# A change to a kernel

A Trainium2 kernel in Tile. Each change is traced through the code before it is run; then its result is given, and at the end why.

## The inputs

The reference program's inputs, by name, type and shape:

~~~text
L0_attn_a_x: float32 [8, 512, 128]
L0_attn_a_time_maa_x: float32 [128]
L0_attn_a_time_maa_w: float32 [128]
L0_attn_a_time_maa_k: float32 [128]
L0_attn_a_time_maa_v: float32 [128]
L0_attn_a_time_maa_r: float32 [128]
L0_attn_a_time_maa_g: float32 [128]
L0_attn_a_time_maa_w1: float32 [128, 160]
L0_attn_a_time_maa_w2: float32 [5, 32, 128]
L0_attn_a_time_decay: float32 [128]
L0_attn_a_time_decay_w1: float32 [128, 64]
L0_attn_a_time_decay_w2: float32 [64, 128]
L0_attn_a_time_faaaa: float32 [16, 8]
L0_attn_a_W_r: float32 [128, 128]
L0_attn_a_W_k: float32 [128, 128]
L0_attn_a_W_v: float32 [128, 128]
L0_attn_a_W_g: float32 [128, 128]
L0_attn_a_W_o: float32 [128, 128]
L0_attn_a_ln_gamma: float32 [128]
L0_attn_a_ln_beta: float32 [128]
L0_attn_b_Wq: float32 [128, 128]
L0_attn_b_Wk: float32 [128, 128]
L0_attn_b_Wv: float32 [128, 128]
L0_attn_b_Wo: float32 [128, 128]
L0_attn_b_Wqp: float32 [128, 128]
L0_attn_b_Wkp: float32 [128, 128]
L0_attn_b_lambda_raw: float32 [16]
L0_ffn_router_w: float32 [8, 128]
L0_ffn_w1: float32 [8, 256, 128]
L0_ffn_w2: float32 [8, 128, 256]
~~~

## The kernel

This version passes the check below.

~~~python
import math
from contextlib import ExitStack
import concourse.bass as bass
import concourse.tile as tile
from concourse import mybir
from concourse._compat import with_exitstack
FP = mybir.dt.float32
FR = mybir.dt.float32r
BF = mybir.dt.bfloat16
U32 = mybir.dt.uint32
AF = mybir.ActivationFunctionType
ALU = mybir.AluOpType
AX = mybir.AxisListType
PSUM = bass.MemoryType.PSUM
B, T, C = 8, 512, 128
H, K = 16, 8
NT = T // 128
E, F = 8, 256
LN_EPS = 1e-5
GN_EPS = 1e-5 * 8**2
AMP_EPS = 1e-6
SCALE = 1.0 / math.sqrt(K)
PI = 3.1415925
MASKED = -1e30
LOWEST = -3e38
ROUND = 2.0**23
TRIG, LOGS, GELU = "silu_and_others", "natural_log_exp_and_others", "gelu_and_others"
PAIR = 2
TILES = PAIR * T * 2 // 128 + E - 1
COLS = dict(ident=128, tie=64, mean=128, iota=TILES + 1, which=2, reset=E * PAIR * NT)
MIX_COLS = dict(sel=64, block=128, center=128, pmean=128)
BF_COLS = dict(mask=T, before=128, ones=128)
def columns(table):
    at, n = {}, 0
    for name, w in table.items():
        at[name] = slice(n, n + w)
        n += w
    return at, n
@with_exitstack
def hybrid_layer_kernel(
    ctx: ExitStack,
    tc: tile.TileContext,
    x: bass.AP,
    vecs: bass.AP,
    maa_w1: bass.AP,
    maa_w2: bass.AP,
    dec_w1: bass.AP,
    dec_w2: bass.AP,
    w_rkvgo: bass.AP,
    w_attn: bass.AP,
    w_ao: bass.AP,
    router: bass.AP,
    experts: bass.AP,
    consts: bass.AP,
    mix_consts: bass.AP,
    bf_consts: bass.AP,
    out: bass.AP,
    qk_dram: bass.AP,
    mv_dram: bass.AP,
    av_dram: bass.AP,
    xs0_dram: bass.AP,
    xs1_dram: bass.AP,
    ys0_dram: bass.AP,
    ys1_dram: bass.AP,
):
    nc = tc.nc
    xs_dram, ys_dram = (xs0_dram, xs1_dram), (ys0_dram, ys1_dram)
    V, G, A, PE, SP = nc.vector, nc.gpsimd, nc.scalar, nc.tensor, nc.sync
    cp = ctx.enter_context(tc.tile_pool(name="const", bufs=1))
    me = ctx.enter_context(tc.tile_pool(name="moe", bufs=1))
    at = ctx.enter_context(tc.tile_pool(name="feat", bufs=1))
    pe_ = ctx.enter_context(tc.tile_pool(name="pe", bufs=3, space=PSUM))
    def const(name, shape, src=None, dtype=FP, eng=None, pool=None):
        t = (pool or cp).tile(shape, dtype, tag=name, name=name)
        if src is not None:
            (eng or SP).dma_start(t, src)
        return t
    def bank(name, pool=None, tag="e"):
        return (pool or pe_).tile([128, T], FP, tag=tag, name=name)
    xb = [cp.tile([128, NT, C], FP, tag=f"x{b}", name=f"x{b}") for b in range(B)]
    def load_x(b):
        SP.dma_start(xb[b], x[b].rearrange("(t p) c -> p t c", p=128))
    load_x(0)
    cols, n_cols = columns(COLS)
    cst = const("cst", [128, n_cols], consts, eng=A)
    ident, head_mean = cst[:, cols["ident"]], cst[:, cols["mean"]]
    vec = const("vec", [128, 11], vecs, eng=A)
    maa_x, maa_f, decay, u = vec[:, 0:1], vec[:, 1:6], vec[:, 6:7], vec[:, 7:8]
    gamma, beta, lam_c = vec[:, 8:9], vec[:, 9:10], vec[:, 10:11]
    rwt = const("rwt", [128, E], router)
    wv = const("wv", [128, C], w_attn[:, 4 * C : 5 * C])
    wao = const("wao", [128, C], w_ao)
    bcols, n_bcols = columns(BF_COLS)
    in_bf = const("in_bf", [128, n_bcols], dtype=BF)
    def filled(name, shape, value):
        t = const(name, shape)
        G.memset(t, value)
        return t
    neg_half = filled("neg_half", [128, NT], -0.5)
    euler = filled("euler", [128, PAIR * NT], math.e)
    ones = filled("ones", [128, 1], 1.0)
    amp_eps = filled("amp_eps", [128, 1], AMP_EPS)
    gn_eps = filled("gn_eps", [128, 1], GN_EPS)
    wah = const("wah", [128, 4 * C], dtype=FR)
    wal = const("wal", [128, 4 * C], dtype=FR)
    with tc.tile_pool(name="parts", bufs=1) as pp:
        wa = const("wa", [128, 4 * C], w_attn[:, 0 : 4 * C], pool=pp)
        V.tensor_copy(wah, wa)
        V.tensor_tensor(wal, wa, wah.bitcast(FP), ALU.subtract)
        fb = const("fb", [128, n_bcols], bf_consts, pool=pp)
        V.tensor_copy(in_bf, fb)
        zero = const("zero", [128, C], pool=pp)
        G.memset(zero, 0.0)
        for i in range(2):
            SP.dma_start(
                xs_dram[i].rearrange("(j p) c -> p j c", p=128), zero.unsqueeze(1).to_broadcast([128, TILES, C])
            )
    visit = dict(table=None, load=None, acts=[])
    def follows(ins, before):
        tc.add_manual_dep(
            ins, before.name,
            mybir.DependencyInfo(mybir.DependencyClass.NoSync, mybir.DependencyReason.DATA),
            reason="activation tables",
        )
    def act(table, *args, **kw):
        if table != visit["table"]:
            load = A.preload_act_table_set(table).ins
            for ins in [visit["load"]] * (visit["load"] is not None) + visit["acts"]:
                follows(load, ins)
            visit.update(table=table, load=load, acts=[])
        ins = A.activation(*args, **kw).ins
        follows(ins, visit["load"])
        visit["acts"].append(ins)
    act(GELU, lam_c, lam_c, AF.Tanh)
    G.tensor_scalar(lam_c, lam_c, -0.25, None, ALU.mult)
    G.tensor_scalar(gamma, gamma, -0.25, None, ALU.mult)
    G.tensor_scalar(beta, beta, 0.5, None, ALU.mult)
    def normalized(b, pool, tag="xn", bufs=1):
        def tile_(name, shape, bufs=1):
            return pool.tile([128, NT, *shape], FP, tag=tag + name, name=tag + name, bufs=bufs)
        st, mv, rs, xn = tile_("st", [6]), tile_("mv", [2]), tile_("rs", []), tile_("", [C], bufs)
        for t in range(NT):
            V.bn_stats(st[:, t, :], xb[b][:, t, :])
        for t in range(NT):
            V.bn_aggr(mv[:, t, :], st[:, t, :])
        G.tensor_scalar(rs, mv[:, :, 1], LN_EPS, None, ALU.add)
        G.tensor_tensor(rs, rs, neg_half, ALU.pow)
        for t in range(NT):
            V.tensor_scalar(
                xn[:, t, :], xb[b][:, t, :], mv[:, t, 0:1], rs[:, t : t + 1], ALU.subtract, ALU.mult
            )
        return xn
    def transposed(xn, p):
        for t in range(NT):
            PE.transpose(p[:, t * 128 : (t + 1) * 128], xn[:, t, :], ident)
        return p
    def product(p, wh, wl, xh, xl):
        PE.matmul(p, wh, xh, start=True, stop=False)
        PE.matmul(p, wh, xl, start=False, stop=False)
        PE.matmul(p, wl, xh, start=False, stop=True)
    def run(*lists):
        n = max(map(len, lists), default=0)
        done = [0] * len(lists)
        for i in range(n):
            for k, steps in enumerate(lists):
                while done[k] * n < (i + 1) * len(steps):
                    steps[done[k]]()
                    done[k] += 1
    def last_of_pool():
        return next(
            i for i in reversed(nc.cur_bb.bb.instructions)
            if i.engine == mybir.EngineType.Pool and "Tensor" in type(i).__name__
        )
    group_of = [0]
    def moe(bs, last):
        turn = group_of[0] % 2
        group_of[0] += 1
        xs, ys = xs_dram[turn], ys_dram[turn]
        TT = NT * len(bs)
        n_tiles = TT * 2 + E - 1
        w = {"xn": []}
        def small(name, shape, dtype=FP, bufs=1):
            return me.tile([128, *shape], dtype, tag=f"{name}{len(shape)}", name=name, bufs=bufs)
        lg = small("lg", [PAIR * NT, E], bufs=2)[:, 0:TT]
        def norm(k):
            xn = normalized(bs[k], me, "xg", 2)
            w["xn"].append(xn)
            xnt = me.tile([128, T], FP, tag="xgt", name="xgt")
            A.copy(xnt, transposed(xn, bank("pt")))
            pl = bank("pl")
            for t in range(NT):
                PE.matmul(
                    pl[:, t * E : (t + 1) * E], xnt[:, t * 128 : (t + 1) * 128], rwt, start=True, stop=True
                )
            V.tensor_copy(lg[:, k * NT : (k + 1) * NT], pl[:, : NT * E].rearrange("p (t e) -> p t e", e=E))
        def rank():
            other = lg.unsqueeze(2).to_broadcast([128, TT, E, E])
            own = lg.unsqueeze(3).to_broadcast([128, TT, E, E])
            front = small("front", [PAIR * NT, E, E], BF)[:, 0:TT]
            level = small("level", [PAIR * NT, E, E], BF)[:, 0:TT]
            V.tensor_tensor(level, other, own, ALU.is_equal)
            V.tensor_tensor(front, other, own, ALU.is_gt)
            flat = level.rearrange("p t e f -> p t (e f)")
            G.tensor_tensor(flat, flat, cst[:, cols["tie"]].unsqueeze(1).to_broadcast([128, TT, E * E]), ALU.mult)
            G.tensor_tensor(front, front, level, ALU.add)
            ahead = small("ahead", [PAIR * NT, E])[:, 0:TT]
            V.tensor_reduce(ahead, front, AX.X, ALU.add)
            w["sel"] = sel = small("sel", [2, PAIR * NT, E])[:, :, 0:TT]
            V.tensor_tensor(
                sel, ahead.unsqueeze(1).to_broadcast([128, 2, TT, E]),
                cst[:, cols["which"]].unsqueeze(2).unsqueeze(3).to_broadcast([128, 2, TT, E]), ALU.is_equal,
            )
            w["m"] = m = small("m", [E, PAIR * NT], BF)[:, :, 0:TT]
            V.tensor_tensor(m.rearrange("p e t -> p t e"), sel[:, 0], sel[:, 1], ALU.add)
        def place():
            sel, m = w["sel"], w["m"]
            p = bank("pp")
            before, total = (
                p[:, i * E * TT : (i + 1) * E * TT].rearrange("p (e t) -> p e t", e=E) for i in range(2)
            )
            PE.matmul(before, in_bf[:, bcols["before"]], m, start=True, stop=True)
            PE.matmul(total, in_bf[:, bcols["ones"]], m, start=True, stop=True)
            sums = small("sums", [E, PAIR * NT])[:, :, 0:TT]
            reset = cst[:, cols["reset"]].rearrange("p (e t) -> p e t", e=E)[:, :, 0:TT]
            V.tensor_copy(sums, total)
            incl = small("incl", [E, PAIR * NT])[:, :, 0:TT]
            for e in range(E):
                V.tensor_tensor_scan(incl[:, e, :], reset[:, e, :], sums[:, e, :], 0.0, ALU.mult, ALU.add)
            ends = small("ends", [3, E])
            V.tensor_scalar(ends[:, 0], incl[:, :, TT - 1], 1.0 / 128, 63.5 / 128, ALU.mult, ALU.add)
            V.tensor_scalar(ends[:, 0], ends[:, 0], ROUND, ROUND, ALU.add, ALU.subtract)
            V.tensor_tensor_scan(
                ends[:, 1], ones.to_broadcast([128, E]), ends[:, 0], 0.0, ALU.mult, ALU.add
            )
            V.tensor_tensor(ends[:, 2], ends[:, 1], ends[:, 0], ALU.subtract)
            V.tensor_tensor(incl, incl, sums, ALU.subtract)
            V.scalar_tensor_tensor(
                incl, ends[:, 2].unsqueeze(2).to_broadcast([128, E, TT]), 128.0, incl, ALU.mult, ALU.add
            )
            V.tensor_tensor(incl, incl, before, ALU.add)
            own = small("own", [2, PAIR * NT, E])[:, :, 0:TT]
            slot = incl.rearrange("p e t -> p t e").unsqueeze(1).to_broadcast([128, 2, TT, E])
            V.tensor_tensor(own, sel, slot, ALU.mult)
            at_ = small("at", [2, PAIR * NT])[:, :, 0:TT]
            V.tensor_reduce(at_, own, AX.X, ALU.add)
            w["slot"] = slots = small("slots", [2, PAIR * NT], U32, bufs=2)[:, :, 0:TT]
            V.tensor_copy(slots, at_)
            of = small("of", [TILES, E])[0:1, 0:n_tiles]
            V.tensor_tensor(
                of, ends[0:1, 1].unsqueeze(1).to_broadcast([1, n_tiles, E]),
                cst[0:1, cols["iota"]][:, 0:n_tiles].unsqueeze(2).to_broadcast([1, n_tiles, E]), ALU.is_le,
            )
            tile_of = small("tile_of", [TILES])[0:1, 0:n_tiles]
            V.tensor_reduce(tile_of, of, AX.X, ALU.add)
            w["expert"] = expert = small("expert", [TILES], U32, bufs=2)[0:1, 0:n_tiles]
            V.tensor_scalar(expert, tile_of, E - 1.0, None, ALU.min)
        def weigh():
            sel = w["sel"]
            own = small("own", [2, PAIR * NT, E])[:, :, 0:TT]
            V.tensor_tensor(own, sel, lg.unsqueeze(1).to_broadcast([128, 2, TT, E]), ALU.mult)
            w["gate"] = g = small("gate", [2, PAIR * NT], bufs=2)[:, :, 0:TT]
            V.tensor_reduce(g, own, AX.X, ALU.add)
            d = small("d", [PAIR * NT])[:, 0:TT]
            V.tensor_tensor(d, g[:, 1], g[:, 0], ALU.subtract)
            G.tensor_tensor(d, euler[:, 0:TT], d, ALU.pow)
            V.tensor_scalar(g[:, 0], d, 1.0, None, ALU.add)
            V.reciprocal(g[:, 0], g[:, 0])
            V.tensor_tensor(g[:, 1], d, g[:, 0], ALU.mult)
        def scatter(k, t, i):
            q = k * NT + t
            with tc.issue_after(last_of_pool()):
                ins = G.indirect_dma_start(
                    xs, bass.IndirectOffsetOnAxis(ap=w["slot"][:, i, q : q + 1], axis=0), w["xn"][k][:, t, :], None,
                    bounds_check=n_tiles * 128 - 1,
                ).ins
            key = f"slots of {bs[0]} {last}"
            tc.declare_no_dep(ins, group=key, reason="other slots")
            tc.add_to_no_dep_group(key, ins)
        def fetch(p):
            js = range(2 * p, min(2 * p + 2, n_tiles))
            if p % 2 == 0:
                n = min(4, n_tiles - 2 * p)
                xt = me.tile([128, 4, C], FP, tag="xs", name="xs", bufs=2)
                SP.dma_start(xt[:, 0:n], xs[256 * p : 256 * p + 128 * n].rearrange("(j p) c -> p j c", p=128))
                w["xt", p // 2] = xt, n
            w["wt", p] = []
            for j in js:
                e = SP.value_load(w["expert"][0:1, j : j + 1], min_val=0, max_val=E - 1)
                wt_ = me.tile([128, 2 * F], FP, tag="wt", name="wt", bufs=6)
                SP.dma_start(wt_, experts[bass.ds(e * 128, 128), :])
                w["wt", p].append(wt_)
        def up(p):
            if p % 2 == 0:
                xt, n = w["xt", p // 2]
                px = bank("px")
                for j in range(n):
                    PE.transpose(px[:, j * 128 : (j + 1) * 128], xt[:, j, :], ident)
                w["xT"] = me.tile([128, 4 * C], FP, tag="xT", name="xT", bufs=2)
                A.copy(w["xT"][:, 0 : n * 128], px[:, 0 : n * 128])
            ws = w["wt", p]
            ph = bank("ph")
            for j in range(len(ws)):
                s = (2 * (p % 2) + j) * 128
                for i in range(2):
                    r = (2 * j + i) * 128
                    PE.matmul(
                        ph[:, r : r + 128], ws[j][:, i * 128 : (i + 1) * 128], w["xT"][:, s : s + 128],
                        start=True, stop=True,
                    )
            w["h", p] = h = me.tile([128, T], FP, tag="h", name="h", bufs=3)
            act(GELU, h[:, 0 : len(ws) * 256], ph[:, 0 : len(ws) * 256], AF.Gelu)
        def down(p):
            h, ws = w.pop(("h", p)), w.pop(("wt", p))
            if p % 2 == 0:
                w["py"] = bank("py")
            py = w["py"]
            for j in range(len(ws)):
                s = (2 * (p % 2) + j) * 128
                for i in range(2):
                    r = (2 * j + i) * 128
                    PE.matmul(
                        py[:, s : s + 128], h[:, r : r + 128], ws[j][:, F + i * 128 : F + (i + 1) * 128],
                        start=(i == 0), stop=(i == 1),
                    )
            if p % 2 or p == n_pairs - 1:
                c = p // 2
                n = min(4, n_tiles - 4 * c)
                yb = me.tile([128, 4, C], FP, tag="yb", name="yb", bufs=2)
                A.copy(yb[:, 0:n].rearrange("p j c -> p (j c)"), py[:, 0 : n * 128])
                SP.dma_start(ys[4 * c * 128 : (4 * c + n) * 128].rearrange("(j p) c -> p j c", p=128), yb[:, 0:n])
        def collect(k, t, i):
            b, q = bs[k], k * NT + t
            yg = me.tile([128, C], FP, tag="yg", name="yg", bufs=6)
            with tc.issue_after(last_of_pool()):
                G.indirect_dma_start(
                    yg, None, ys, bass.IndirectOffsetOnAxis(ap=w["slot"][:, i, q : q + 1], axis=0),
                    bounds_check=n_tiles * 128 - 1,
                )
            V.scalar_tensor_tensor(
                xb[b][:, t, :], yg, w["gate"][:, i, q : q + 1], xb[b][:, t, :], ALU.mult, ALU.add
            )
            if last and t == NT - 1 and i == 1:
                SP.dma_start(out[b].rearrange("(t p) c -> p t c", p=128), xb[b])
        n_pairs = -(-n_tiles // 2)
        ks = range(len(bs))
        sort = [lambda k=k: norm(k) for k in ks] + [rank, place, weigh]
        each = [(k, t, i) for k in ks for t in range(NT) for i in range(2)]
        scatters = [lambda a=a: scatter(*a) for a in each]
        def tiles(lo, hi):
            lo, hi = (min(3 * i, n_pairs) for i in (lo, hi))
            def step(p):
                if p == lo:
                    fetch(p)
                if p < hi:
                    up(p)
                if p > lo:
                    down(p - 1)
                if p + 1 < hi:
                    fetch(p + 1)
            return [lambda p=p: step(p) for p in range(lo, hi + 1)]
        return sort, scatters, tiles, [lambda a=a: collect(*a) for a in each]
    class Group:
        def __init__(self, bs, last):
            self.sort, self.scatters, self.tiles, self.collects = moe(bs, last)
    def features(b):
        w = {}
        def norm():
            xn = normalized(b, at)
            p = transposed(xn, bank("pt"))
            w["xnt"] = xnt = at.tile([128, T], FP, tag="xnt", name="xnt")
            A.copy(xnt, p)
            w["xh"] = at.tile([128, T], FR, tag="xh", name="xh")
            A.copy(w["xh"], p)
            w["xl"] = at.tile([128, T], FR, tag="xl", name="xl")
            V.tensor_tensor(w["xl"], xnt, w["xh"].bitcast(FP), ALU.subtract)
        def projected(i):
            p = bank("pj")
            s = slice(i * C, (i + 1) * C)
            product(p, wah[:, s], wal[:, s], w["xh"], w["xl"])
            return p
        def wide(tag):
            return at.tile([128, 2, T], FP, tag=tag, name=tag)
        def part(f, full, times=1.0):
            hi = at.tile([128, 2, T], FR, tag="hi", name="hi")
            G.tensor_scalar(hi, full, times, 1.0, ALU.mult, ALU.mult)
            lo = at.tile([128, 2, T], FR, tag="lo", name="lo")
            V.scalar_tensor_tensor(lo, full, times, hi.bitcast(FP), ALU.mult, ALU.subtract)
            for i, src in enumerate((hi, lo)):
                r = 24 * i + 8 * f
                for side in range(2):
                    SP.dma_start(
                        qk_dram[b, side, r : r + 8].rearrange("d h t -> h d t"), src[:, side, :].bitcast(FP)
                    )
        def raws():
            w["raw"], w["y"] = wide("t1"), wide("t2")
            for i in range(2):
                p = projected(i)
                A.copy(w["raw"][:, i, :], p)
                A.activation(w["y"][:, i, :], p, AF.Abs)
            part(0, w["raw"])
        def values():
            p = bank("pv")
            for t in range(NT):
                s = slice(t * 128, (t + 1) * 128)
                PE.matmul(p[:, s], w["xnt"][:, s], wv, start=True, stop=True)
            v = at.tile([128, T], FP, tag="v", name="v")
            A.copy(v, p)
            SP.dma_start(av_dram[b], v.rearrange("p (t c) -> p t c", c=C))
        def softplus():
            raw, y = w["raw"], w["y"]
            act(LOGS, y, y, AF.Exp, scale=-1.0)
            w["amp"], w["d"] = amp, d = wide("t3"), wide("t4")
            act(LOGS, amp, y, AF.Ln, bias=ones)
            V.tensor_scalar(d, y, 1.0, 1.0, ALU.add, ALU.subtract)
            G.tensor_tensor(d, y, d, ALU.subtract)
            V.scalar_tensor_tensor(d, raw, 0.0, d, ALU.max, ALU.add)
            V.tensor_tensor(amp, amp, d, ALU.add)
            A.activation(y, amp, AF.Square)
            w["p"] = []
            for i in range(2):
                p = bank("pq")
                PE.matmul(p, head_mean, y[:, i, :], start=True, stop=True)
                w["p"].append(p)
        def normed():
            y, amp, d = w["y"], w["amp"], w["d"]
            for i in range(2):
                act(LOGS, y[:, i, :], w["p"][i], AF.Ln, bias=amp_eps)
            act(LOGS, y, y, AF.Exp, scale=-0.5)
            A.activation(d, y, AF.Square)
            for i in range(2):
                V.scalar_tensor_tensor(d[:, i, :], w["p"][i], AMP_EPS, d[:, i, :], ALU.add, ALU.mult)
            V.scalar_tensor_tensor(y, d, 3.0, y, ALU.subtract, ALU.mult)
            for i, c in enumerate((lam_c, neg_half[:, 0:1])):
                V.scalar_tensor_tensor(amp[:, i, :], amp[:, i, :], c, y[:, i, :], ALU.mult, ALU.mult)
        def phases():
            th, sn, amp = wide("t1"), wide("t4"), w["amp"]
            for i in range(2):
                act(TRIG, th[:, i, :], projected(2 + i), AF.Tanh)
            act(TRIG, sn, th, AF.Sin, scale=PI)
            act(TRIG, th, th, AF.Sin, scale=PI / 2)
            V.tensor_tensor(sn, sn, amp, ALU.mult)
            part(2, sn)
            A.activation(th, th, AF.Square)
            V.scalar_tensor_tensor(th, th, 0.5, amp, ALU.subtract, ALU.mult)
            part(1, th, -2.0)
        return [norm, raws, values], [softplus, normed], [phases]
    firsts = [Group((2 * g, 2 * g + 1), False) for g in range(B // 2)]
    seconds = [Group(bs, True) for bs in ((0, 1), (2, 3), (4, 5), (6,), (7,))]
    none = ([], [], [])
    taken = [
        (firsts[0], 3, {4: (0, 2), 5: (2, 4)}, 6),
        (firsts[1], 5, {6: (0, 2), 7: (2, 4)}, 8),
        (firsts[2], 7, {8: (0, 2), 9: (2, 4)}, 10),
        (firsts[3], 9, {11: (0, 2), 13: (2, 4)}, 14),
        (seconds[0], 13, {15: (0, 2), 17: (2, 4)}, 18),
        (seconds[1], 17, {19: (0, 2), 21: (2, 4)}, 22),
        (seconds[2], 21, {23: (0, 4)}, 24),
        (seconds[3], 23, {}, None),
    ]
    def beside(turn):
        collects, sort, scatters, tiles_ = [], [], [], []
        for group, sorted_, of, collected in taken:
            if turn == collected:
                collects += group.collects
            if turn == sorted_:
                sort += group.sort
            if turn == sorted_ + 1:
                scatters += group.scatters
            if turn in of:
                tiles_ += group.tiles(*of[turn])
        return collects, sort, scatters, tiles_
    with (
        tc.tile_pool(name="rwc", bufs=1) as rc,
        tc.tile_pool(name="rw1", bufs=1) as rw,
        tc.tile_pool(name="rw2", bufs=2) as rw2,
        tc.tile_pool(name="pmm", bufs=4, space=PSUM) as mm,
        tc.tile_pool(name="pyt", bufs=1, space=PSUM) as py,
    ):
        mcols, n_mcols = columns(MIX_COLS)
        mst = const("mst", [128, n_mcols], mix_consts, eng=A, pool=rc)
        sel_j = mst[:, mcols["sel"]].rearrange("p (a m) -> p a m", a=2)
        block, center, pmean = (mst[:, mcols[n]] for n in ("block", "center", "pmean"))
        mw1 = const("mw1", [128, 160], maa_w1, eng=A, pool=rc)
        mw2a = const("mw2a", [128, C], maa_w2[0:128, :], eng=A, pool=rc)
        mw2b = const("mw2b", [32, C], maa_w2[128:160, :], eng=A, pool=rc)
        dw1 = const("dw1", [128, 64], dec_w1, eng=A, pool=rc)
        dw2 = const("dw2", [64, C], dec_w2, eng=A, pool=rc)
        wt = const("wt", [128, 5, C], w_rkvgo, eng=A, pool=rc)
        w_r, w_k, w_v, w_g, w_o = (wt[:, i, :] for i in range(5))
        for b in range(1, B):
            load_x(b)
        kept = {}
        def mix_inputs(b):
            w = {}
            def mbank(name):
                return bank(name, mm, "mm")
            def norm():
                xn = normalized(b, rw)
                xnt = rw2.tile([128, T + 1], FP, tag="xnt", name="xnt")
                G.memset(xnt[:, 0:1], 0.0)
                A.copy(xnt[:, 1 : T + 1], transposed(xn, mbank("pt")))
                w["xn"] = xnt[:, 1 : T + 1]
                w["xx"] = xx = rw.tile([128, T], FP, tag="xx", name="xx")
                G.tensor_tensor(xx, xnt[:, 0:T], w["xn"], ALU.subtract)
                w["xm"] = rw.tile([128, T], FP, tag="xm", name="xm")
                V.scalar_tensor_tensor(w["xm"], xx, maa_x, w["xn"], ALU.mult, ALU.add)
            def tanhs():
                pa = mbank("pa")
                PE.matmul(pa, mw1[:, 0:128], w["xm"], start=True, stop=True)
                w["ma"] = rw.tile([128, T], FP, tag="ma", name="ma")
                act(GELU, w["ma"], pa, AF.Tanh)
                pb = mbank("pb")
                PE.matmul(pb[0:32, :], mw1[:, 128:160], w["xm"], start=True, stop=True)
                w["mb"] = rw.tile([32, T], FP, tag="mb", name="mb")
                act(GELU, w["mb"], pb[0:32, :], AF.Tanh)
            def mixed(f):
                pf = mbank("pf")
                if f < 4:
                    s = slice(32 * f, 32 * f + 32)
                    PE.matmul(pf, mw2a[s, :], w["ma"][s, :], start=True, stop=True)
                else:
                    PE.matmul(pf, mw2b, w["mb"], start=True, stop=True)
                xf = rw.tile([128, T], FP, tag="xf", name="xf", bufs=3)
                V.scalar_tensor_tensor(xf, pf, maa_f[:, f : f + 1], w["xx"], ALU.add, ALU.mult)
                G.tensor_tensor(xf, xf, w["xn"], ALU.add)
                w[f] = xf
            def projected(f, weight):
                p = mbank("p")
                PE.matmul(p, weight, w[f], start=True, stop=True)
                return p
            def decays():
                pd = mbank("pd")
                PE.matmul(pd[0:64, :], dw1, w[0], start=True, stop=True)
                w["td"] = rw.tile([64, T], FP, tag="td", name="td")
                act(GELU, w["td"], pd[0:64, :], AF.Tanh)
            def kept_as(name, f, weight):
                p = projected(f, weight)
                w[name] = rw2.tile([128, T], FP, tag=name, name=name)
                A.copy(w[name], p)
            def values():
                kept_as("vt", 2, w_v)
                for m in range(4):
                    SP.dma_start(mv_dram[b, :, :, m].rearrange("h a t -> a h t"), w["vt"][32 * m : 32 * m + 32])
                w["vr"] = []
                src = mv_dram[b].rearrange("h a m t -> h (a m t)")
                for jp in range(K // 2):
                    vr = rw.tile([128, 2, T], FP, tag="vr", name="vr", bufs=5)
                    SP.dma_start(
                        vr.rearrange("p j t -> p (j t)"),
                        src[:, 2 * jp * T : (2 * jp + 2) * T].unsqueeze(1).to_broadcast([H, K, 2 * T]),
                    )
                    w["vr"].append(vr)
            def bonus():
                w["ruk"] = rw2.tile([128, T], FP, tag="ruk", name="ruk")
                V.scalar_tensor_tensor(w["ruk"], w["rt"], u, w["kt"], ALU.mult, ALU.mult)
            def gate():
                p = projected(4, w_g)
                w["g"] = rw2.tile([128, T], FP, tag="g", name="g")
                act(GELU, w["g"], p, AF.Tanh, scale=0.5)
                V.scalar_tensor_tensor(w["g"], w["g"], 1.0, p, ALU.add, ALU.mult)
            def exps():
                pw = mbank("pw")
                PE.matmul(pw, dw2, w["td"], start=True, stop=True)
                wd = rw2.tile([128, T], FP, tag="wd", name="wd")
                act(LOGS, wd, pw, AF.Exp, bias=decay)
                act(LOGS, wd, wd, AF.Exp, scale=-1.0)
                w["wd"] = wd
                kept[b] = w
            return [
                norm,
                tanhs,
                lambda: (mixed(0), mixed(2)),
                lambda: (decays(), mixed(1)),
                lambda: (values(), mixed(3)),
                lambda: (kept_as("kt", 1, w_k), mixed(4)),
                lambda: (kept_as("rt", 3, w_r), bonus(), gate()),
            ], [exps]
        def recur(b):
            w = kept[b]
            kvs = []
            def states(jp):
                if jp == 0:
                    w["yt"] = bank("yt", py, "yt")
                yt = w["yt"]
                kv = rw.tile([128, 2, T], FP, tag="kv", name="kv", bufs=3)
                V.tensor_tensor(kv, w["vr"][jp], w["kt"].unsqueeze(1).to_broadcast([128, 2, T]), ALU.mult)
                S = rw.tile([128, 2, T + 1], FP, tag="S", name="S", bufs=2)
                G.memset(S[:, :, 0:1], 0.0)
                for j in range(2):
                    V.tensor_tensor_scan(S[:, j, 1 : T + 1], w["wd"], kv[:, j, :], 0.0, ALU.mult, ALU.add)
                G.tensor_tensor(kv, S[:, :, 0:T], w["rt"].unsqueeze(1).to_broadcast([128, 2, T]), ALU.mult)
                kvs.append(kv)
                if jp % 2:
                    for m in range(4):
                        PE.matmul(
                            yt[32 * m : 32 * m + 32, :], sel_j[:, jp // 2, :], kvs[-2 + m // 2][:, m % 2, :],
                            start=(jp == 1), stop=(jp == 3),
                        )
            def centered():
                p = bank("pb", mm, "mm")
                PE.matmul(p, block, w["ruk"], start=True, stop=True)
                y = rw.tile([128, T], FP, tag="yn", name="y")
                V.tensor_tensor(y, p, w["vt"], ALU.mult)
                V.tensor_tensor(y, w["yt"], y, ALU.add)
                w["yc"] = yc = bank("yc", py, "yt")
                PE.matmul(yc, center, y, start=True, stop=True)
                sq = rw.tile([128, T], FP, tag="sq", name="sq")
                A.activation(sq, yc, AF.Square)
                w["p"] = bank("pv", mm, "mm")
                PE.matmul(w["p"], pmean, sq, start=True, stop=True)
            def normed():
                ri = rw.tile([128, T], FP, tag="sq", name="ri")
                act(LOGS, ri, w["p"], AF.Ln, bias=gn_eps)
                act(LOGS, ri, ri, AF.Exp, scale=-0.5)
                yn = rw.tile([128, T], FP, tag="yn", name="yn")
                A.activation(yn, ri, AF.Square)
                V.scalar_tensor_tensor(yn, w["p"], GN_EPS, yn, ALU.add, ALU.mult)
                V.scalar_tensor_tensor(ri, yn, 3.0, ri, ALU.subtract, ALU.mult)
                V.scalar_tensor_tensor(yn, w["yc"], gamma, ri, ALU.mult, ALU.mult)
                V.scalar_tensor_tensor(yn, yn, beta, w["g"], ALU.add, ALU.mult)
                po = bank("po", mm, "mm")
                for t in range(NT):
                    s = slice(t * 128, (t + 1) * 128)
                    PE.matmul(po[:, s], yn[:, s], w_o, start=True, stop=True)
                V.tensor_tensor(xb[b], po.rearrange("p (t c) -> p t c", c=C), xb[b], ALU.add)
            return [lambda jp=jp: states(jp) for jp in range(K // 2)] + [centered], [normed]
        for i in range(B + 1):
            r1 = mix_inputs(i) if i < B else ([], [])
            r2 = recur(i - 1) if 0 <= i - 1 < B else ([], [])
            p = features(i - 7) if 0 <= i - 7 < B else none
            collects, sort, scatters, tiles_ = beside(i)
            run(r1[0], collects + scatters + sort, r2[0], p[0])
            run(tiles_)
            run(r1[1] + p[1], r2[1])
            run(p[2])
    with (
        tc.tile_pool(name="atc", bufs=1) as ac,
        tc.tile_pool(name="at2", bufs=2) as at2,
        tc.tile_pool(name="ate", bufs=4) as ae,
        tc.tile_pool(name="ats", bufs=4, space=PSUM) as ps,
        tc.tile_pool(name="ato", bufs=1, space=PSUM) as po_,
    ):
        NB = 4
        qs = [ac.tile([128, 4, T], FR, tag=f"qs{i}", name=f"qs{i}") for i in range(NB)]
        ks = [ac.tile([128, 4, T], FR, tag=f"ks{i}", name=f"ks{i}") for i in range(NB)]
        for i in range(NB):
            V.tensor_copy(ks[i][96:98].rearrange("p h t -> p (h t)"), ones[96:98].to_broadcast([2, 4 * T]))
        va = ac.tile([128, NT, H, 32], FP, tag="va", name="va")
        G.memset(va, 0.0)
        G.memset(va[:, :, :, 8:9], 1.0)
        mask_of_query = in_bf[:, bcols["mask"]]
        def load_v(b):
            v = at2.tile([128, NT, C], FP, tag="v", name="v", bufs=1)
            SP.dma_start(v, av_dram[b])
            A.copy(va[:, :, :, 0:8].rearrange("p t h d -> p (t h) d"), v.rearrange("p t (h d) -> p (t h) d", d=K))
        def load(n):
            b, g = divmod(n, 4)
            hs = slice(4 * g, 4 * g + 4)
            q, k = qs[n % NB], ks[n % NB]
            for dst, side, src in (
                (q[0:48], 0, slice(0, 48)), (k[0:48], 1, slice(0, 48)), (k[48:96], 1, slice(0, 48)),
                (q[48:72], 0, slice(24, 48)), (q[72:96], 0, slice(0, 24)),
            ):
                SP.dma_start(dst.bitcast(FP), qk_dram[b, side, src, hs, :])
        def maxima(n):
            q, k = qs[n % NB], ks[n % NB]
            top = at2.tile([128, 4, NT], FP, tag="top", name="top", bufs=2)
            def block(h, ibs):
                sc = bank("sa", ps, "sc")
                for ib in ibs:
                    at0 = 256 if ib == 1 else 0
                    w = max(256, (ib + 1) * 128)
                    PE.matmul(
                        sc[:, at0 : at0 + w], q[0:96, h, ib * 128 : (ib + 1) * 128], k[0:96, h, 0:w],
                        start=True, stop=True,
                    )
                for ib in ibs:
                    at0 = 256 if ib == 1 else 0
                    w = (ib + 1) * 128
                    masked = at2.tile([128, T], BF, tag="masked", name="masked")
                    V.tensor_tensor_reduce(
                        masked[:, 0:w], sc[:, at0 : at0 + w], mask_of_query[:, T - w : T], 1.0, LOWEST,
                        ALU.add, ALU.max, top[:, h, ib : ib + 1],
                    )
            def end():
                p = bank("pm")
                PE.transpose(p[0:16, 0:128], top.rearrange("p h i -> p (h i)"), ident)
                m = at2.tile([16, 2, 128], FR, tag="m", name="m")
                A.mul(m[:, 0, :], p[0:16, 0:128], -1.0)
                V.scalar_tensor_tensor(
                    m[:, 1, :], p[0:16, 0:128], -1.0, m[:, 0, :].bitcast(FP), ALU.mult, ALU.subtract
                )
                for i in range(2):
                    SP.dma_start(
                        q[96 + i : 97 + i].rearrange("p h (i t) -> p (h i) t", i=NT).bitcast(FP),
                        m[:, i, :].bitcast(FP),
                    )
            return [(lambda h=h, ibs=ibs: block(h, ibs)) for h in range(4) for ibs in ((0, 1), (2,), (3,))], end
        ao_of = {}
        def attend(n):
            b, g = divmod(n, 4)
            q, k = qs[n % NB], ks[n % NB]
            po = bank("po", po_, "po")
            exs = {}
            def block(jb, hp):
                i0 = jb * 128
                n = T - i0
                ex = ae.tile([128, 2, T], FP, tag="ex", name="ex")
                d = 0 if n >= 256 else 128
                for a in range(2):
                    h = 2 * hp + a
                    sc = bank("sb", ps, "sc")
                    PE.matmul(
                        sc[:, 0 : n + d], k[0:98, h, i0 : i0 + 128], q[0:98, h, T - n - d : T], start=True, stop=True
                    )
                    act(LOGS, ex[:, a, 0:n], sc[:, d : d + n], AF.Exp, scale=SCALE)
                G.affine_select(
                    ex[:, :, 0:128], ex[:, :, 0:128], pattern=[[0, 2], [1, 128]], compare_op=ALU.is_ge, fill=0.0,
                    base=0, channel_multiplier=-1,
                )
                exs[jb, hp] = ex
            def mix(jb):
                i0 = jb * 128
                for h in range(4):
                    PE.matmul(
                        po[32 * h : 32 * h + 32, i0:T], va[:, jb, 4 * g + h, :], exs[jb, h // 2][:, h % 2, 0 : T - i0],
                        start=(jb == 0), stop=(jb == NT - 1),
                    )
            def end():
                os_ = at2.tile([128, T], FP, tag="os", name="os")
                A.copy(os_, po)
                pt = bank("pto")
                for t in range(NT):
                    PE.transpose(pt[:, t * 128 : (t + 1) * 128], os_[:, t * 128 : (t + 1) * 128], ident)
                pq = pt.rearrange("p (t h d) -> p (t h) d", t=NT, h=4)
                rec = at2.tile([128, NT * 4], FP, tag="rec", name="rec")
                V.reciprocal(rec, pq[:, :, 8])
                if g == 0:
                    ao_of[b] = at2.tile([128, NT, 4, 4 * K], FP, tag="ao", name="ao", bufs=1)
                ao = ao_of[b]
                V.tensor_tensor(
                    ao[:, :, g, :].rearrange("p t (h d) -> p t h d", d=K),
                    pt.rearrange("p (t h d) -> p t h d", t=NT, h=4)[:, :, :, 0:K],
                    rec.rearrange("p (t h) -> p t h", h=4).unsqueeze(3).to_broadcast([128, NT, 4, K]),
                    ALU.mult,
                )
                if g < 3:
                    return
                pa = bank("pa")
                for t in range(NT):
                    PE.transpose(
                        pa[:, t * 128 : (t + 1) * 128], ao[:, t, :, :].rearrange("p g d -> p (g d)"), ident
                    )
                aot = at2.tile([128, T], FP, tag="os", name="aot")
                A.copy(aot, pa)
                pw = bank("pw")
                for t in range(NT):
                    s = slice(t * 128, (t + 1) * 128)
                    PE.matmul(pw[:, s], aot[:, s], wao, start=True, stop=True)
                V.tensor_tensor(xb[b], pw.rearrange("p (t c) -> p t c", c=C), xb[b], ALU.add)
            return block, mix, end
        UNITS = 4 * B
        def tops(*units):
            steps = []
            for n in units:
                if n < UNITS:
                    blocks, end = maxima(n)
                    steps += blocks + [end]
            return steps
        load_v(0)
        for n in range(4):
            load(n)
        run(tops(0, 1))
        for i in range(B):
            p = features(i + 2) if i + 2 < B else none
            u = 4 * i
            for g in range(4):
                n = u + g
                half = g // 2
                if g % 2 == 0:
                    collects, sort, scatters, tiles_ = beside(B + 1 + 2 * i + half)
                    dmas = collects + scatters
                    m = len(dmas) // 2
                    beside_ = (
                        (dmas[:m], sort + (p[0] if half == 0 else [])), (dmas[m:], p[1] if half == 0 else [])
                    )
                if g == 0:
                    run(tiles_, tops(n + 2, n + 3))
                    if i > 0:
                        run(trig)
                    trig = p[2]
                    if i > 0:
                        load_v(i)
                block, mix, end = attend(n)
                steps = []
                for j in range(8):
                    jb, hp = divmod(j, 2)
                    steps.append(lambda jb=jb, hp=hp: block(jb, hp))
                    if j % 2 == 0 and j > 0:
                        steps.append(lambda jb=jb: mix(jb - 1))
                steps.append(lambda: mix(NT - 1))
                run(steps, tops(n + 3) if g in (1, 2) else [], *beside_[g % 2])
                end()
                if n + 4 < UNITS:
                    load(n + 4)
        for group in (seconds[3], seconds[4]):
            run(group.sort if group is seconds[4] else [])
            run(group.scatters if group is seconds[4] else [])
            run(group.tiles(0, 4))
            run(group.collects)
def _constants(np):
    def filled(table):
        at, n = columns(table)
        return at, np.zeros((128, n), np.float32)
    head = np.arange(128) // K
    same = (head[:, None] == head[None, :]).astype(np.float32)
    e, t, at = np.arange(E), np.arange(PAIR * NT), np.arange(128)
    cols, c = filled(COLS)
    c[:, cols["ident"]] = np.eye(128)
    c[:, cols["tie"]] = (e[None, :] < e[:, None]).astype(np.float32).reshape(1, 64)
    c[:, cols["mean"]] = same / K
    c[:, cols["iota"]] = np.arange(TILES + 1)
    c[:, cols["which"]] = np.arange(2)
    c[:, cols["reset"]] = np.broadcast_to(t > 0, (E, PAIR * NT)).reshape(1, -1)
    order = _order(np)
    phead = head[order]
    psame = (phead[:, None] == phead[None, :]).astype(np.float32)
    mcols, m = filled(MIX_COLS)
    sel = np.zeros((128, 2, 32), np.float32)
    for a in range(2):
        sel[at, a, 16 * a + head] = 1.0
    m[:, mcols["sel"]] = sel.reshape(128, 64)
    m[:, mcols["block"]] = head[:, None] == phead[None, :]
    m[:, mcols["center"]] = np.eye(128) - psame / K
    m[:, mcols["pmean"]] = psame / K
    bcols, f = filled(BF_COLS)
    mask = np.zeros((128, T), np.float32)
    mask[:, T - 128 :] = np.where(at[None, :] <= at[:, None], 0.0, MASKED)
    f[:, bcols["mask"]] = mask
    f[:, bcols["before"]] = at[:, None] < at[None, :]
    f[:, bcols["ones"]] = 1.0
    return c, m, f
def _order(np):
    order = np.zeros(C, np.int64)
    for h in range(H):
        for j in range(K):
            order[32 * (j % 4) + 16 * (j // 4) + h] = h * K + j
    return order
def kernel(**inputs):
    import numpy as np
    import concourse.bacc as bacc
    from concourse.bass_utils import run_bass_kernel_spmd
    a = {n: np.asarray(v) for n, v in inputs.items()}
    p, q = "L0_attn_a_", "L0_attn_b_"
    order = _order(np)
    consts, mix_consts, bf_consts = _constants(np)
    w1 = a["L0_ffn_w1"].transpose(0, 2, 1)
    w2 = a["L0_ffn_w2"].reshape(E, C, 2, 128).transpose(0, 3, 2, 1).reshape(E, 128, 2 * C)
    laid = {
        "x": a[p + "x"],
        "vecs": np.stack(
            [a[p + "time_maa_" + n] for n in "xwkvrg"]
            + [a[p + "time_decay"], a[p + "time_faaaa"].reshape(C), a[p + "ln_gamma"][order], a[p + "ln_beta"][order]]
            + [np.repeat(a[q + "lambda_raw"], K)],
            axis=1,
        ),
        "maa_w1": a[p + "time_maa_w1"],
        "maa_w2": a[p + "time_maa_w2"].reshape(160, C),
        "dec_w1": a[p + "time_decay_w1"],
        "dec_w2": a[p + "time_decay_w2"],
        "w_rkvgo": np.stack(
            [a[p + "W_r"], a[p + "W_k"], a[p + "W_v"][:, order], a[p + "W_g"][:, order], a[p + "W_o"][order]], axis=1
        ),
        "w_attn": np.concatenate([a[q + n] for n in ("Wq", "Wk", "Wqp", "Wkp", "Wv")], axis=1),
        "w_ao": a[q + "Wo"],
        "router": a["L0_ffn_router_w"].T,
        "experts": np.concatenate([w1, w2], axis=2).reshape(E * 128, 2 * F),
        "consts": consts,
        "mix_consts": mix_consts,
        "bf_consts": bf_consts,
    }
    nc = bacc.Bacc("TRN2", target_bir_lowering=False, num_devices=1)
    arrays, args = {}, []
    for name, v in laid.items():
        v = np.ascontiguousarray(v)
        arrays[f"in_{name}_dram"] = v
        args.append(
            nc.dram_tensor(f"in_{name}_dram", v.shape, mybir.dt.from_np(v.dtype), kind="ExternalInput").ap()
        )
    args.append(nc.dram_tensor("out_dram", (B, T, C), FP, kind="ExternalOutput").ap())
    for name, shape in (
        ("qk_dram", (B, 2, 6 * K, H, T)),
        ("mv_dram", (B, H, 2, 4, T)),
        ("av_dram", (B, 128, NT, C)),
        ("xs0_dram", (TILES * 128, C)),
        ("xs1_dram", (TILES * 128, C)),
        ("ys0_dram", (TILES * 128, C)),
        ("ys1_dram", (TILES * 128, C)),
    ):
        args.append(nc.dram_tensor(name, shape, FP, kind="Internal").ap())
    with tile.TileContext(nc, schedule_with_timeline_sim=True) as tc:
        hybrid_layer_kernel(tc, *args)
    r = run_bass_kernel_spmd(nc, [arrays], core_ids=[0])
    return r.results[0]["out_dram"]
~~~

## The check

Each version is built for the chip and then run in the instruction-level simulator with its race detector on. The run must end, and the outputs must be finite and agree with the reference within bounds. A version can fail by a data race, a semaphore race, a deadlock, NaN or inf, wrong values, a read of memory that it has not written, or a refusal by the build. The simulator fills memory that was never written with NaN and refuses most reads of bytes that still belong to an earlier tile. Tile gives a tile its slot at its first write; tiles of one tag take their slots in the order in which the code first writes them, while other ready work may be reordered; a deadlock over slots is found when the kernel is built.

## Change 1, to the kernel above

~~~diff
--- before.py
+++ after.py
@@ -448,27 +448,29 @@
     seconds = [Group(bs, True) for bs in ((0, 1), (2, 3), (4, 5), (6,), (7,))]
     none = ([], [], [])
     taken = [
-        (firsts[0], 3, {4: (0, 2), 5: (2, 4)}, 6),
-        (firsts[1], 5, {6: (0, 2), 7: (2, 4)}, 8),
-        (firsts[2], 7, {8: (0, 2), 9: (2, 4)}, 10),
-        (firsts[3], 9, {11: (0, 2), 13: (2, 4)}, 14),
-        (seconds[0], 13, {15: (0, 2), 17: (2, 4)}, 18),
-        (seconds[1], 17, {19: (0, 2), 21: (2, 4)}, 22),
-        (seconds[2], 21, {23: (0, 4)}, 24),
-        (seconds[3], 23, {}, None),
+        (firsts[0], 3, {3: (0, 4), 4: (4, 16)}, {4: (0, 2), 5: (2, 4)}, {6: (0, 8), 7: (8, 16)}),
+        (firsts[1], 5, {5: (0, 4), 6: (4, 16)}, {6: (0, 2), 7: (2, 4)}, {8: (0, 16)}),
+        (firsts[2], 7, {7: (0, 4), 8: (4, 16)}, {8: (0, 2), 9: (2, 4)}, {9: (0, 8), 10: (8, 16)}),
+        (firsts[3], 9, {9: (0, 4), 10: (4, 16)}, {11: (0, 2), 13: (2, 4)}, {14: (0, 8), 15: (8, 16)}),
+        (seconds[0], 13, {13: (0, 6), 14: (6, 16)}, {15: (0, 2), 17: (2, 4)}, {17: (0, 4), 18: (4, 10), 19: (10, 16)}),
+        (seconds[1], 17, {17: (0, 6), 18: (6, 16)}, {19: (0, 2), 21: (2, 4)}, {21: (0, 4), 22: (4, 10), 23: (10, 16)}),
+        (seconds[2], 21, {21: (0, 6), 22: (6, 16)}, {23: (0, 4)}, {23: (0, 6), 24: (6, 16)}),
+        (seconds[3], 23, {24: (0, 8)}, {}, {}),
     ]
     def beside(turn):
-        collects, sort, scatters, tiles_ = [], [], [], []
-        for group, sorted_, of, collected in taken:
-            if turn == collected:
-                collects += group.collects
+        sort, scatters, tiles_, collects = [], [], [], []
+        for group, sorted_, scattered, tiled, collected in taken:
+            if turn in collected:
+                lo, hi = collected[turn]
+                collects += group.collects[lo:hi]
             if turn == sorted_:
                 sort += group.sort
-            if turn == sorted_ + 1:
-                scatters += group.scatters
-            if turn in of:
-                tiles_ += group.tiles(*of[turn])
-        return collects, sort, scatters, tiles_
+            if turn in scattered:
+                lo, hi = scattered[turn]
+                scatters += group.scatters[lo:hi]
+            if turn in tiled:
+                tiles_ += group.tiles(*tiled[turn])
+        return sort, scatters, tiles_, collects
     with (
         tc.tile_pool(name="rwc", bufs=1) as rc,
         tc.tile_pool(name="rw1", bufs=1) as rw,
@@ -628,8 +630,8 @@
             r1 = mix_inputs(i) if i < B else ([], [])
             r2 = recur(i - 1) if 0 <= i - 1 < B else ([], [])
             p = features(i - 7) if 0 <= i - 7 < B else none
-            collects, sort, scatters, tiles_ = beside(i)
-            run(r1[0], collects + scatters + sort, r2[0], p[0])
+            sort, scatters, tiles_, collects = beside(i)
+            run(r1[0], sort + scatters if sort else scatters, collects, r2[0], p[0])
             run(tiles_)
             run(r1[1] + p[1], r2[1])
             run(p[2])
@@ -778,11 +780,12 @@
                 n = u + g
                 half = g // 2
                 if g % 2 == 0:
-                    collects, sort, scatters, tiles_ = beside(B + 1 + 2 * i + half)
-                    dmas = collects + scatters
-                    m = len(dmas) // 2
+                    sort, scatters, tiles_, collects = beside(B + 1 + 2 * i + half)
+                    m = 0 if sort else len(scatters) // 2
+                    c = len(collects) if sort else len(collects) // 2
                     beside_ = (
-                        (dmas[:m], sort + (p[0] if half == 0 else [])), (dmas[m:], p[1] if half == 0 else [])
+                        (collects[:c], scatters[:m], sort + (p[0] if half == 0 else [])),
+                        (collects[c:], scatters[m:], p[1] if half == 0 else []),
                     )
                 if g == 0:
                     run(tiles_, tops(n + 2, n + 3))
~~~

### Trace

1. The diff, hunk by hunk.
 - `taken`: each group now has dicts for scatter, tile and collect turns, with ranges. Buffers: `xs_dram`, `ys_dram`, `xb`, and the `me` tags `xg`, `slots2`, `gate2`, `expert1`.
 - `beside`: slices the lists and returns sort, scatters, tiles, collects.
 - First main loop: collects become a list of their own beside `sort + scatters`, where collects formerly came first in one list.
 - Attention loop: collects, scatters and sort become three lists, with split counts `m` and `c`.

2. Coverage of the ranges. `each` has 2*4*2 = 16 entries for a pair and 8 for a single. `firsts[0]` scatters (0,4)+(4,16) and collects (0,8)+(8,16); `firsts[1]` collects (0,16); `seconds[0]` collects (0,4)+(4,10)+(10,16). Every pair covers 0..15 once. `seconds[3]` scatters (0,8), and its tiles and collects come in the tail loop. Nothing is skipped or doubled.

3. Is any scatter issued before its slots exist? In turn 3 the list is norm, norm, rank, place, weigh, then scatters 0..3, so `w["slot"]` is set by `place` first. In attention turns with a sort, `m = 0` moves the scatters to the second half, after the run holding `sort`. Turn 13 for `seconds[0]` and turn 21 for `seconds[2]` both take that route. Closed.

4. Does a tile stage read xs before all scatters? `firsts[0]` finishes scattering in turn 4's first run, and `run(tiles_)` follows. `firsts[3]` finishes at 10 and tiles at 11. `seconds[2]` finishes at 22 and tiles at 23. Closed by code order plus tracked DRAM dependencies; the no-dep group covers only scatters of one group.

5. Do later readers of `xb` see complete collects? `features(0)` norm is in turn 7, and collects 0..7 (b=0) are in turn 6. `features(1)` is in turn 8, b=1 in turn 7. `features(2)` is in turn 9, b=2 in turn 8. `features(4)` is in turn 13, b=4 in turn 9. `features(6)` is in turn 17, b=6 in turn 14. `features(7)` is in turn 19, b=7 in turn 15. All in order.

6. The slot rings must be counted, because collects now last longer. `slots` and `gate` are `bufs=2`, shared by all groups under one tag each.
 - Turn 3: `firsts[0]` takes slot 0. Turn 5: `firsts[1]` takes slot 1.
 - Turn 7: `firsts[2]` needs a free slot. `firsts[1]` is collected only in turn 8. `firsts[0]` still has `collects[8:16]` in this same turn 7. Before the change its last collect was in turn 6.
 So the third `gate` can take only the slot of `firsts[0]`, after all eight of the turn-7 collects have read it. Does the order of turn 7 permit that?

7. Turn 7 by hand: `run(r1[0], sort + scatters, collects, r2[0], p[0])`. Lengths are 7, 9 (5 sort + 4 scatters), 8, 5, 3, so n = 9. The collect list steps while `done*9 < (i+1)*8`: i=0 gives 0<8, one step; i=3 gives 27<32, the fourth; i=4 gives 36<40, the fifth; i=7 gives 63<64, the eighth. The sort list advances one per i: norm at 0 and 1, rank at 2, place at 3, weigh at 4. Within one i the sort list is served before collects. Four collects of `firsts[0]` (the fifth to eighth) are therefore written after `weigh` of `firsts[2]`, and five after `place`.

8. A late reader alone need not block: other ready work may be reordered, so those collects could be scheduled ahead of the waiting first write. Is a collect tied to that write? It is: `with tc.issue_after(last_of_pool()):` wraps the `G.indirect_dma_start`. `last_of_pool` picks the latest Pool instruction whose type name contains "Tensor".

9. For the fourth collect, at i=3, `place` has only VectorE and TensorE work. The latest such Pool instruction is the `G.tensor_tensor(xf, ...)` of `mixed(1)`, which r1 ran at i=3 (27<28). It does not need the new slots. That one closes.

10. For the fifth collect, at i=4, r1 runs nothing (36<35 is false) and `weigh` has just run. Its last Pool operation is `G.tensor_tensor(d, euler[:, 0:TT], d, ALU.pow)`. So the collect must issue after that pow. The pow reads `d`, written by `V.tensor_tensor(d, g[:, 1], g[:, 0], ALU.subtract)`, which reads `g`, first written by `V.tensor_reduce(g, own, AX.X, ALU.add)` into the third `gate` tile.

11. The chain closes on itself. The third gate's first write waits for release of `firsts[0]`'s gate. That release depends on every accessor, including the fifth collect's `V.scalar_tensor_tensor(... w["gate"][:, i, q : q + 1] ...)`. That instruction reads `yg`, filled by the fifth collect's DMA. That DMA is ordered after the pow, and the pow needs the third gate. No reordering breaks this, since each link is a data, slot or explicit edge. `slots` joins it too: the fifth DMA reads `firsts[0]`'s `slots`, so the copy into the third `slots` is also stuck.

12. Same question for the other turns. Turn 9: `firsts[3]` takes the slot of `firsts[1]`, done in turn 8. Turn 13: `seconds[0]` takes that of `firsts[2]`, done at 10. Turn 17: `seconds[1]` takes that of `firsts[3]`, done at 15. Turn 21: `seconds[2]` takes that of `seconds[0]`, done at 19. Turn 23: `seconds[3]` takes that of `seconds[1]`, whose last six collects share the turn. There the collect list has 12 entries with `seconds[1]`'s six first, and n = 12. The four sort steps fall at i=0,3,6,9, so those six are written by i=5, before place at 6. Only turn 7 is cyclic.

13. `xg` (bufs=2): turn 7 norms reuse tiles whose scatters ended in turn 6. `expert` is last read by the fetches of turn 5 for `firsts[0]`. The ys0 writes of `firsts[2]` start in turn 8, after the turn-7 reads in code. These close.

14. Weighing: data ranges, DRAM order and feature inputs hold. The turn-7 cycle among the gate slot, the pow and the issue edge exists on every schedule, and a slot cycle is detected while the kernel is built, before any value is computed. The forecast is a deadlock reported by the build.

Verdict before the run: it deadlocks (chance of passing: 5 in 100).

### Result

The version deadlocked.

~~~text
DeadlockException: Deadlock detected!
Tile slots_2564 (needed by I-2565, InstTensorCopy from kernel.py::247) is waiting for a slot of tag 'slots2' of pool 'moe' (bufs=2); all of that tag's slots are held by slots_1520, slots_781.
Tile gate_2608 (needed by I-2609, InstTensorReduce from kernel.py::262) is waiting for a slot of tag 'gate2' of pool 'moe' (bufs=2); all of that tag's slots are held by gate_1537, gate_798.
Tile wt_3367 (needed by I-3368, InstDMACopy from kernel.py::290) is waiting for a slot of tag 'wt' (without tag= or offset=, a tile's tag is its name) of pool 'moe' (bufs=6); all of that tag's slots are held by wt_3251, wt_3262, wt_3288, wt_3299, wt_3324, wt_3335.
Tile xg_4120 (needed by I-4131, InstTensorScalarPtr from kernel.py::149) is waiting for a slot of tag 'xg' (without tag= or offset=, a tile's tag is its name) of pool 'moe' (bufs=2); all of that tag's slots are held by xg_2376, xg_2458.
If the tiles on a line above must be live at the same time, raise bufs= for their tag or give some of them another tag.
  line 904, in kernel: with tile.TileContext(nc, schedule_with_timeline_sim=True) as tc:
~~~

## Trying a fix

Steps 10 and 11 found it: `slots_2564` and `gate_2608` belong to `firsts[2]`; `slots_781` and `gate_798` to `firsts[0]`, whose `7: (8, 16)` sets it off. The repair must write those reads before turn 7; turn 6 needs no extra buffer.

~~~diff
--- before.py
+++ after.py
@@ -449,5 +449,5 @@
     none = ([], [], [])
     taken = [
-        (firsts[0], 3, {3: (0, 4), 4: (4, 16)}, {4: (0, 2), 5: (2, 4)}, {6: (0, 8), 7: (8, 16)}),
+        (firsts[0], 3, {3: (0, 4), 4: (4, 16)}, {4: (0, 2), 5: (2, 4)}, {6: (0, 16)}),
         (firsts[1], 5, {5: (0, 4), 6: (4, 16)}, {6: (0, 2), 7: (2, 4)}, {8: (0, 16)}),
         (firsts[2], 7, {7: (0, 4), 8: (4, 16)}, {8: (0, 2), 9: (2, 4)}, {9: (0, 8), 10: (8, 16)}),
~~~

All sixteen collects of `firsts[0]` then precede `place` and `weigh` of `firsts[2]`, so no reader of the old slots is tied to the new pow. Its tiles end in turn 5, so the turn 6 collects follow every ys0 write. No memory is added. Turn 23 still mixes collects with a sort, but the six of `seconds[1]` come before `place`. The remaining risk is an ordering fault in the later turns that the build had not reached. Chance of passing: 88 in 100.

The patched version passed the check.

The run confirms that the build and the check pass with all of `firsts[0]`'s collects in turn 6; it was not run on a chip. The patch cures the fault for the check and gives up one group's split over turns 6 and 7. The cause says "must write those reads before turn 7", which is too strict: by the same reasoning they could be written in turn 7 ahead of `place`, or the `gate` and `slots` tags could be given a third buffer. The first was not run.

## Why change 1 failed

A ring slot frees only after every reader of its tile, and reordering cannot undo an explicit issue edge. A reader placed by such an edge behind work that needs the tile waiting for that same slot therefore closes a cycle. The rule comes from the code and the message. Before the change, `firsts[0]`'s collects all ran in turn 6, ahead of the turn 7 sort, and that protected the two-slot rings.

On a chip. The build stops while the instructions are being ordered, so no program exists and nothing reaches a chip.

The trace in hindsight. Steps 6, 7, 10 and 11 decided it and hold, step 10 above all. The recount agrees: n=9, the fourth collect at i=3, the fifth at i=4, four collects after `weigh`, five after `place`. In turn 23 n=12, with `seconds[1]`'s six collects ending at i=5 and `place` at i=6. The failing build settles that the cycle is real. The patched version keeps every other range of the new schedule, so its pass supports the closed doubts on xs, ys and feature order for that simulator run. It no longer tests `firsts[0]`'s collects in turn 7.

To carry over. When consumers of a ring-buffered tile are moved later, count the live tiles per tag at the next allocation. Where the new tile must wait for the old tile's slot, check whether any edge that reordering must keep, such as the issue edge of `issue_after(last_of_pool())`, puts the old tile's reader behind work that needs the new tile.
